# A change to a kernel

A Trainium2 kernel in raw Bass. Each change is traced through the code before it is run; then its result is given, and at the end why.

## The inputs

The reference program's inputs, by name, type and shape:

~~~text
x: float32 [10000, 512]
src: int32 [20000]
dst: int32 [20000]
L0_gnn_W1: float32 [512, 1024]
L0_gnn_att_src1: float32 [4, 256]
L0_gnn_att_dst1: float32 [4, 256]
L0_gnn_b1: float32 [1024]
L0_gnn_W2: float32 [1024, 1024]
L0_gnn_att_src2: float32 [4, 256]
L0_gnn_att_dst2: float32 [4, 256]
L0_gnn_b2: float32 [1024]
L0_gnn_fcW: float32 [1024, 512]
L0_gnn_fcb: float32 [512]
L0_ffn_gate_w: float32 [1, 512, 8]
L0_ffn_experts: float32 [8, 512, 512]
~~~

## The kernel

This version passes the check below. Parts that the changes do not touch are left out, as marked.

~~~python
from contextlib import ExitStack
import concourse.bass as bass
from concourse import mybir
F32 = mybir.dt.float32
F32R = mybir.dt.float32r
BF16 = mybir.dt.bfloat16
I32 = mybir.dt.int32
ALU = mybir.AluOpType
ACT = mybir.ActivationFunctionType
AX = mybir.AxisListType.X
P = 128
N = 10000
E = 20000
D = 512
HEADS, HID = 4, 256
H = HEADS * HID
KD, KH = D // P, H // P
NT = (N + P - 1) // P
LAST = N - (NT - 1) * P
# ... lines 20 to 25 left out
C0, C1 = 128, 32
SLOPE = 0.2
BIG = 1e30
EXPERTS = 8
# ... lines 30 to 41 left out
    def early(self, lag):
        return isinstance(self.n, int) and self.n < lag
def steps(eng, body, before, after=0, tiles=NT):
# ... lines 45 to 56 left out
def gnn_ffn_kernel(nc, x, src, dst, W1, att_src1, att_dst1, b1, W2, att_src2, att_dst2, b2, fcW, fcb,
                   gate_w, experts, out):
    ctx = ExitStack()
    with ctx:
        def sb(name, shape, dt=F32):
            return ctx.enter_context(nc.sbuf_tensor(name, shape, dt))
        def sem(name):
            return ctx.enter_context(nc.semaphore(name))
# ... lines 65 to 70 left out
        ps = [ctx.enter_context(nc.psum_tensor(f"ps{n}", [P, 1024], F32)) for n in range(4)]
        ident = sb("ident", [P, P])
        ones = sb("ones", [P, P])
        before = sb("before", [P, P])
        tile_base = sb("tile_base", [P, TT])
        node_id = sb("node_id", [P, TT])
        iota = sb("iota", [P, P])
# ... lines 78 to 85 stand in the diff
            return gat_weights.enter_context(nc.sbuf_tensor(name, shape, dt))
        wA_hi = sbw("wA_hi", [P, KD * H], F32R)
        wA_lo = sbw("wA_lo", [P, KD * H], F32R)
        wB_hi = sbw("wB_hi", [P, KH * H], F32R)
        wB_lo = sbw("wB_lo", [P, KH * H], F32R)
        early = ExitStack()
# ... lines 92 to 135 left out
        w_in = [sem("w_in0"), sem("w_in1")]
        w_hi_done = sem("w_hi_done")
        w_lo_done = sem("w_lo_done")
# ... lines 139 to 163 left out
        def sbg(name, shape, dt=F32):
            return gat.enter_context(nc.sbuf_tensor(name, shape, dt))
# ... lines 166 to 172 left out
        near_h = [sbg(f"near_h{c}", [P, 2, H]) for c in range(2)]
        diag = [sbg("diag0", [P, HEADS, C0]), sbg("diag1", [P, HEADS, C1])]
# ... lines 175 to 193 stand in the diff
        act_lo = sbg("act_lo", [P, H], F32R)
        result = sbg("result", [P, 2, H])
        bias_row = sbg("bias_row", [P, H])
        m_ix = sbg("m_ix", [P, 2], I32)
        m_row = sbg("m_row", [P, P, 2], I32)
# ... lines 199 to 208 left out
        x_h = sbg("x_h", [P, H])
        x_hot_t = sbg("x_hot_t", [P, P])
        x_hot = sbg("x_hot", [P, P])
# ... lines 212 to 218 stand in the diff
        xT = sbg("xT", [P, D])
# ... lines 220 to 228 stand in the diff
                def s(name):
                    return sem(f"{name}_{n}")
# ... lines 231 to 235 left out
                self.diag_ready = s("diag_ready")
                self.spread = s("spread")
# ... lines 238 to 243 stand in the diff
                self.denom_read = s("denom_read")
                self.gathered_ready = s("gathered_ready")
# ... lines 246 to 268 left out
        x_again_got = sem("x_again_got")
        x_plus_ready = sem("x_plus_ready")
        var_ready = sem("var_ready")
# ... lines 272 to 353 left out
        W_PIECES = [(W1, 0, p) for p in range(2)] + [(W2, 1, p) for p in range(4)]
        def w_view(w, piece):
            return w.rearrange("(k p) n -> p k n", p=P)[:, 2 * piece:2 * piece + 2, :]
        def more_chunks(eng, t, body):
            count = eng.value_load(table[0:1, 1, bass.ds(t.n, 1)], min_val=0, max_val=E // P + 1)
            with eng.If(count > 0):
                before_it = eng.value_load(table[0:1, 2, bass.ds(t.n, 1)], min_val=0, max_val=E // P + 1)
                with eng.Fori(0, count) as j:
                    body(before_it + j, j)
        @block.sync
        def _(sp):
# ... lines 365 to 368 left out
            for n, (w, layer, piece) in enumerate(W_PIECES):
                if n >= 2:
                    sp.wait_ge(w_hi_done, n - 1)
                    sp.wait_ge(w_lo_done, n - 1)
                sp.dma_start(stage[:, n % 2, :].rearrange("p (k n) -> p k n", k=2), w_view(w, piece)).then_inc(w_in[n % 2], 16)
                if piece == 0:
                    if layer == 1:
                        sp.wait_ge(w_lo_done, 2)
                    for m, a in enumerate(((att_src1, att_dst1), (att_src2, att_dst2))[layer]):
                        sp.dma_start(att_vec[:, m, :], a.rearrange("(o h) c -> o (h c)", o=1).to_broadcast((P, H))).then_inc(att_in[layer], 16)
            def store_h1(t):
# ... lines 380 to 383 left out
                sp.dma_start(h_rows[0][bass.ds(t.n * P, P), :], h_out[:, t.s, :]).then_inc(h1_stored[t.s], 16)
            def load_x(t):
# ... lines 386 to 389 left out
                rows = P if not (isinstance(t.n, int) and t.n == NT - 1) else LAST
                sp.dma_start(x_in[0:rows, t.s, :], x[bass.ds(t.n * P, rows), :]).then_inc(x_got[t.s], 16)
# ... lines 392 to 395 left out
            sp.dma_start(att_rows[0].rearrange("(t p) a -> p t a", p=P), att[0][:, 0:NT, :]).then_inc(att_stored, 16)
            for n in range(2):
                sp.wait_ge(h1_stored[n], 16 * ((NT + 1 - n) // 2))
            sp.wait_ge(att_stored, 16)
            sp.sem_inc(phase, 1)
# ... lines 401 to 413 stand in the diff
                    if t is None:
                        return
                    first = sp.value_load(table[0:1, 0, bass.ds(t.n, 1)], min_val=0, max_val=E)
                    if not t.early(2):
                        sp.wait_ge(L.max_ready, t.n - 1)
                    rows = packed[bass.ds(first, 2 * P), :]
                    sp.dma_start(ix[:, t.s, :, :], rows.rearrange("(c p) w -> p c w", p=P)).then_inc(L.listed[t.s], 16)
                    sp.dma_start(dst_row[:, t.s, :, :].rearrange("p e w -> p (e w)"),
                                 packed[bass.ds(first, C0 + C1), :].rearrange("(o e) w -> o (e w)", o=1).to_broadcast((P, 2 * (C0 + C1)))).then_inc(L.listed[t.s], 16)
                def own_rows(t):
                    if t is None:
                        return
                    if not t.early(2):
                        sp.wait_ge(L.gathered_ready, t.n - 1)
                    sp.dma_start(own[:, t.s, :], h_rows[n][bass.ds(t.n * P, P), :]).then_inc(L.own_got[t.s], 16)
                def x_rows(t):
# ... lines 430 to 440 stand in the diff
                    def body(v, j):
                        first = sp.value_load(table[0:1, 0, bass.ds(t.n, 1)], min_val=0, max_val=E)
                        start = nc.s_assert_within(first + j * P + (C0 + C1), 0, E + P, skip_runtime_bounds_check_because="a tile's chunks end at most a chunk past the last edge")
                        rows = packed[bass.ds(start, P), :]
                        sp.wait_ge(used, v + 1)
                        sp.dma_start(to[0][:], rows).then_inc(listed, 16)
                        sp.dma_start(to[1][:].rearrange("p e w -> p (e w)"),
                                     rows.rearrange("(o e) w -> o (e w)", o=1).to_broadcast((P, 2 * P))).then_inc(listed, 16)
                    more_chunks(sp, t, body)
                def store(t):
                    if t is None:
                        return
                    if n == 0:
                        sp.wait_ge(L.copied, 2 * (t.n + 1))
                        sp.dma_start(h_rows[1][bass.ds(t.n * P, P), :], result[:, t.s, :]).then_inc(L.stored[t.s], 16)
                    else:
                        sp.wait_ge(xn2_ready, t.n + 1)
                        rows = P if not (isinstance(t.n, int) and t.n == NT - 1) else LAST
# ... lines 459 to 468 stand in the diff
                for m in range(2):
                    sp.wait_ge(L.stored[m], 16 * (n + 1) * ((NT + 1 - m) // 2))
                if n == 0:
                    sp.wait_ge(L.extra_read, NT)
                    sp.dma_start(att_rows[1].rearrange("(t p) a -> p t a", p=P), att[1][:, 0:NT, :]).then_inc(att_stored, 16)
# ... lines 474 to 485 left out
        def _(pool):
# ... lines 487 to 510 left out
            def scatter(k, c, wait):
# ... lines 512 to 515 left out
                pool.tensor_copy(pos_col[:, slot, :], e_pos[:, bass.ds(2 * k + c, 1)]).then_inc(col_copied, 1)
                pool.tensor_copy(row_col[:, slot, :], e_row[:, bass.ds(2 * k + c, 1), :].rearrange("p o w -> p (o w)")).then_inc(col_copied, 1)
# ... lines 518 to 532 left out
            for m in range(2):
                pool.memset(near_h[m][:], 0.0)
            pool.memset(near_att[:], 0.0)
            pool.memset(hot_t[:], 0.0)
            pool.memset(m_att[:], 0.0)
# ... lines 538 to 544 stand in the diff
                def fetch(to, rows_of, index, got):
                    pool.indirect_dma_start(out=to, out_offset=None, in_=rows_of,
                                            in_offset=bass.IndirectOffsetOnAxis(ap=index, axis=0),
                                            bounds_check=nodes_end, oob_is_err=False).then_inc(got, 16)
                def spread_diag(to, terms, rows):
                    one = ident[0:rows, 0:to.shape[2]].rearrange("p (o e) -> p o e", o=1).to_broadcast((rows, HEADS, to.shape[2]))
                    return pool.tensor_tensor(to[0:rows, :, :], one, terms.rearrange("p (h o) -> p h o", o=1).to_broadcast((rows, HEADS, to.shape[2])), ALU.mult)
                def gathers(t):
                    if t is None:
                        return
                    if not t.early(2):
                        pool.wait_ge(L.msg_ready, t.n - 1)
                        pool.sem_inc(passed, 1)
                    pool.wait_ge(L.src_ready, t.n + 1)
                    pool.sem_inc(passed, 1)
                    fetch(near_att[:, t.s, 0, :], att_rows[n], src_ok[:, t.s, 0, :], L.att_got[t.s])
                    fetch(near_att[0:C1, t.s, 1, :], att_rows[n], src_ok[0:C1, t.s, 1, :], L.att_got[t.s])
                    fetch(near_h[0][:, t.s, :], h_rows[n], src_ok[:, t.s, 0, :], L.h_got[t.s])
                    fetch(near_h[1][0:C1, t.s, :], h_rows[n], src_ok[0:C1, t.s, 1, :], L.h_got[t.s])
                def diagonals(t):
                    if t is None:
                        return
                    pool.wait_ge(L.att_got[t.s], 32 * (t.h + 1))
                    if not t.early(1):
                        pool.wait_ge(L.spread, t.n)
                    pool.sem_inc(passed, 1)
                    spread_diag(diag[0], near_att[:, t.s, 0, 0:HEADS], C0)
                    spread_diag(diag[1], near_att[0:C1, t.s, 1, 0:HEADS], C1)
                    pool.sem_inc(passed, 1)
                    pool.engine_nop().then_inc(L.diag_ready, 1)
                def own_messages(t):
# ... lines 576 to 582 stand in the diff
                    pool.tensor_tensor(own_msg[:].rearrange("p (h c) -> p h c", h=HEADS), own[:, t.s, :].rearrange("p (h c) -> p h c", h=HEADS),
                                       weight_own[:, t.s, :].rearrange("p (h o) -> p h o", o=1).to_broadcast((P, HEADS, HID)), ALU.mult).then_inc(L.own_ready, 1)
                def m_body(v, j):
# ... lines 586 to 596 left out
                def plus(t):
# ... lines 598 to 609 stand in the diff
                    pool.wait_ge(var_ready, t.n + 1)
# ... lines 611 to 625 stand in the diff
            gat_layer(0, layers[0])
# ... lines 627 to 640 left out
            for e in range(EXPERTS):
                pool.wait_ge(ew_hi_done, e + 1)
                pool.tensor_tensor(ew_lo[:, e, :, :], ew_in[:, e % 2, :, :], ew_hi[:, e, :, :].bitcast(F32), ALU.subtract).then_inc(ew_lo_done, 1)
# ... lines 644 to 656 left out
            def add(t):
                if t is None:
                    return
                pool.wait_ge(y_ready, t.n + 1)
                pool.wait_ge(add_ready, t.n + 1)
                if not t.early(1):
                    pool.wait_ge(added, 16 * t.n)
                pool.sem_inc(passed, 1)
                pool.indirect_dma_start(out=out, out_offset=bass.IndirectOffsetOnAxis(ap=add_at[:, t.s, :], axis=0),
                                        in_=y_tok[:, t.s, :], in_offset=None, bounds_check=tokens_end, oob_is_err=True,
                                        compute_op=ALU.add).then_inc(added, 16)
# ... lines 668 to 672 left out
        def _(act):
            for n, (w, layer, piece) in enumerate(W_PIECES):
                act.wait_ge(w_in[n % 2], 16 * (n // 2 + 1))
                hi = (wA_hi, wB_hi)[layer]
                act.activation(hi[:, piece * 2048:(piece + 1) * 2048], stage[:, n % 2, :], ACT.Copy).then_inc(w_hi_done, 1)
# ... lines 678 to 683 left out
            def high(t):
# ... lines 685 to 689 left out
                act.activation(xT_hi[:, t.s, :], ps[1][:, t.s * 512:t.s * 512 + 512], ACT.Copy).then_inc(xhi_ready, 1)
            def left(t):
# ... lines 692 to 696 left out
                act.activation(h_out[:, t.s, 0:512], ps[2 * t.s][:, 0:512], ACT.Copy).then_inc(h1_left, 1)
# ... lines 698 to 701 left out
            steps(act, step, 2, 1)
# ... lines 703 to 710 stand in the diff
                        act.activation(to[0:rows, m * HID:(m + 1) * HID], h[0:rows, m * HID:(m + 1) * HID], ACT.Copy, scale=w[0:rows, m:m + 1])
# ... lines 712 to 724 left out
                def copy_out(t, half):
                    if t is None or n == 1:
                        return
                    act.wait_ge((L.first_done, L.second_done)[half], t.n + 1)
                    if half == 0 and not t.early(2):
                        act.wait_ge(L.stored[t.s], 16 * t.h)
                    act.activation(result[:, t.s, half * 512:half * 512 + 512], ps[0][:, half * 512:half * 512 + 512], ACT.Copy).then_inc(L.copied, 1)
                def messages(t):
                    if t is None:
                        return
                    act.wait_ge(L.e_ready, t.n + 1)
                    act.wait_ge(L.h_got[t.s], 32 * (t.h + 1))
                    if not t.early(1):
                        act.wait_ge(L.summed, t.n)
                    act.activation(weight_own[:, t.s, :], e_own[:, t.s, :], ACT.Exp)
                    for c in range(2):
# ... lines 741 to 749 stand in the diff
                    act.wait_ge(xn2_turned, t.n + 1)
                    if not t.early(1):
# ... lines 752 to 763 stand in the diff
                act.wait_ge(phase, 10 + 5 * n)
# ... lines 765 to 769 left out
            def split(e):
                act.wait_ge(ew_got[e % 2], 16 * (e // 2 + 1))
                act.activation(ew_hi[:, e, :, :], ew_in[:, e % 2, :, :], ACT.Copy).then_inc(ew_hi_done, 1)
# ... lines 773 to 787 left out
            def high(t):
# ... lines 789 to 793 left out
                act.activation(tT_hi[:, t.s, :], ps[1][:, t.s * 512:t.s * 512 + 512], ACT.Copy).then_inc(tok_hi, 1)
            def scale(t):
# ... lines 796 to 803 left out
                act.activation(y_tok[:, t.s, :], ps[2 * t.s][:, 0:512], ACT.Copy, scale=factor[:, bass.ds(t.n, 1), :].rearrange("p o w -> p (o w)")).then_inc(y_ready, 1)
# ... lines 805 to 809 left out
        def _(pe):
# ... lines 811 to 830 left out
            def products(t):
# ... lines 832 to 837 left out
                if t.early(1):
                    pe.wait_ge(w_lo_done, 2)
                    pe.wait_ge(w_hi_done, 2)
                o = ps[2 * t.s]
                for half in range(2):
                    for k in range(KD):
                        w = slice(k * H + half * 512, k * H + half * 512 + 512)
                        a = slice(k * P, (k + 1) * P)
                        cols = o[:, half * 512:half * 512 + 512]
# ... lines 847 to 849 left out
                cols = ps[3][:, 512:520]
# ... lines 851 to 865 left out
            pe.matmul(ps[3][:, 512:512 + TT], ones[:], other_count[:], start=True, stop=True).then_inc(parts_summed, 1)
# ... lines 867 to 874 stand in the diff
                pe.sem_inc(L.x_used, 1)
                def turn(t):
                    if t is None:
                        return
                    pe.wait_ge(L.gathered_ready, t.n + 1)
                    if not t.early(1):
                        pe.wait_ge(L.lo_ready, t.n)
# ... lines 882 to 916 stand in the diff
                    def m_body(v, j):
                        pe.wait_ge(L.m_diag_ready, v + 1)
                        pe.matmul(ps[3][:, 0:512], ones[:], m_diag[:].rearrange("p h e -> p (h e)"), start=True, stop=True).then_inc(L.m_spread, 1)
                    more_chunks(pe, t, m_body)
                def at_edges(t):
# ... lines 922 to 927 stand in the diff
                def product(t, part, after):
                    if t is None:
                        return
                    if part == 0:
                        pe.wait_ge(L.lo_ready, t.n + 1)
                        if not t.early(1):
                            pe.wait_ge(L.copied, 2 * t.n if n == 0 else t.n)
                    blocks = range(KH) if n == 0 else range(part * KH // 2, (part + 1) * KH // 2)
                    half = part if n == 0 else 0
                    cols = ps[0][:, half * 512:half * 512 + 512]
# ... lines 938 to 943 left out
                    if n == 0 and part == 1:
                        if after is not None:
                            pe.wait_ge(L.e_ready, after.n + 1)
                        else:
                            pe.wait_ge(L.denom_read, NT)
# ... lines 949 to 963 left out
                def gate_product(t, after):
# ... lines 965 to 967 left out
                    if after is not None:
                        pe.wait_ge(L.e_ready, after.n + 1)
                    else:
                        pe.wait_ge(L.denom_read, NT)
                    if not t.early(1):
                        pe.wait_ge(L.extra_read, t.n)
                    for k in range(KD):
                        mm = pe.matmul(ps[3][:, 544:552], xT[:, k * P:(k + 1) * P], gate_cols[:, k, :], start=(k == 0), stop=(k == KD - 1))
# ... lines 976 to 983 stand in the diff
                    gate_turn(s(-1))
# ... lines 985 to 1034 left out
            def product(t):
# ... lines 1036 to 1041 left out
                cols = ps[2 * t.s][:, 0:512]
# ... lines 1043 to 1054 left out
        def _(dve):
# ... lines 1056 to 1077 left out
            for n, (w, layer, piece) in enumerate(W_PIECES):
                hi, lo = ((wA_hi, wA_lo), (wB_hi, wB_lo))[layer]
                cols = slice(piece * 2048, (piece + 1) * 2048)
                dve.wait_ge(w_in[n % 2], 16 * (n // 2 + 1))
# ... lines 1082 to 1093 left out
                dve.wait_ge(w_hi_done, n + 1)
                dve.tensor_tensor(lo[:, cols], stage[:, n % 2, :], hi[:, cols].bitcast(F32), ALU.subtract)
                dve.drain().then_inc(w_lo_done, 1)
# ... lines 1097 to 1114 left out
            def normalise(t):
# ... lines 1116 to 1130 left out
                dve.tensor_scalar(x_norm[:, t.s, :], x_in[:, t.s, :], ln_mv[:, t.s, 0:1], ln_rstd[:, t.s, 0:1],
                                  ALU.subtract, ALU.mult).then_inc(xn_ready, 1)
            def low(t):
# ... lines 1134 to 1136 left out
                dve.tensor_tensor(xT_lo[:, t.s, :], ps[1][:, t.s * 512:t.s * 512 + 512], xT_hi[:, t.s, :].bitcast(F32),
                                  ALU.subtract).then_inc(xlo_ready, 1)
# ... lines 1139 to 1171 left out
            dve.tensor_tensor(table[:, 2, :], loops_scan[:], loops_f[:], ALU.subtract)
            dve.drain().then_inc(table_done, 1)
# ... lines 1174 to 1181 stand in the diff
                dve.sem_inc(L.m_used, 1)
                dve.wait_ge(bias_in, 16 * (n + 1))
                def low(t):
# ... lines 1185 to 1187 left out
                    dve.scalar_tensor_tensor(act_lo[:], ps[1][:], 0.0, act_hi[:].bitcast(F32), ALU.max, ALU.subtract).then_inc(L.lo_ready, 1)
                def leaky(to, a):
                    dve.scalar_tensor_tensor(to, a, SLOPE, a, ALU.mult, ALU.max)
                def sources(t):
                    if t is None:
                        return
                    dve.wait_ge(L.listed[t.s], 32 * (t.h + 1))
                    dve.tensor_scalar(at_tile[:, t.s, :], ix[:, t.s, :, :].bitcast(F32)[:, :, 1], tile_base[:, bass.ds(t.n, 1)], None, ALU.subtract)
                    dve.drain()
                    dve.tensor_scalar(off_tile[:, t.s, :], at_tile[:, t.s, :], float(P), float(NOWHERE), ALU.is_ge, ALU.mult)
# ... lines 1198 to 1203 stand in the diff
                    dve.tensor_scalar(hot[:, t.s, :], iota[:], at_tile[:, t.s, 0:1], None, ALU.is_equal)
                    dve.tensor_scalar(hot1[0:C1, t.s, :], iota[0:C1, :], at_tile[0:C1, t.s, 1:2], None, ALU.is_equal)
                    dve.tensor_scalar(hot_t[:, 0:C0 + C1], dst_row[:, t.s, :, :].bitcast(F32)[:, :, 1], node_id[:, bass.ds(t.n, 1)], None, ALU.is_equal)
                    dve.drain()
                    dve.tensor_scalar(miss[:], hot_t[:, 0:C0 + C1], 1.0, BIG, ALU.subtract, ALU.mult)
                    dve.drain()
                def highest(t):
                    if t is None:
                        return
                    dve.wait_ge(L.spread, t.n + 1)
# ... lines 1214 to 1220 stand in the diff
                    dve.tensor_tensor(top[:], top[:], mine[:, 0:HEADS], ALU.max)
                    dve.drain()
                    def m_body(v, j):
                        dve.wait_ge(L.m_listed, 32 * (v + 1))
                        dve.tensor_scalar(m_small[:, 0:1], m_ix[:].bitcast(F32)[:, 1:2], tile_base[:, bass.ds(t.n, 1)], None, ALU.subtract)
                        dve.tensor_scalar(m_miss[:], m_row[:].bitcast(F32)[:, :, 1], node_id[:, bass.ds(t.n, 1)], None, ALU.is_equal)
                        dve.drain()
                        dve.tensor_scalar(m_small[:, 1:2], m_small[:, 0:1], float(P), float(NOWHERE), ALU.is_ge, ALU.mult)
                        dve.tensor_scalar(m_miss[:], m_miss[:], 1.0, BIG, ALU.subtract, ALU.mult)
                        dve.drain()
                        dve.tensor_tensor(m_src[:], m_ix[:, 0:1], m_small[:, 1:2], ALU.add).then_inc(L.m_src_ready, 1)
                        dve.wait_ge(L.m_spread, v + 1)
                        dve.tensor_tensor(seen[:, :, 0:P], ps[3][:, 0:512].rearrange("p (h e) -> p h e", h=HEADS),
                                          m_miss[:].rearrange("p (o e) -> p o e", o=1).to_broadcast((P, HEADS, P)), ALU.add)
                        dve.drain()
                        dve.tensor_reduce(m_top[:], seen[:, :, 0:P], AX, ALU.max)
                        dve.drain()
                        dve.tensor_tensor(top[:], top[:], m_top[:], ALU.max)
                        dve.drain().then_inc(L.m_used, 1)
                    more_chunks(dve, t, m_body)
                    dve.tensor_tensor(e_own[:, t.s, :], mine[:, 0:HEADS], mine[:, HEADS:2 * HEADS], ALU.add)
                    dve.tensor_tensor(top[:], top[:], mine[:, HEADS:2 * HEADS], ALU.add)
                    dve.tensor_copy(maxima[:, HEADS:2 * HEADS], mine[:, HEADS:2 * HEADS])
                    dve.drain()
                    leaky(maxima[:, 0:HEADS], top[:])
                    leaky(e_own[:, t.s, :], e_own[:, t.s, :])
                    dve.drain()
                    dve.tensor_tensor(e_own[:, t.s, :], e_own[:, t.s, :], maxima[:, 0:HEADS], ALU.subtract)
                    dve.drain().then_inc(L.max_ready, 1)
                def exponents(t):
# ... lines 1251 to 1264 stand in the diff
                        dve.tensor_scalar(x_small[:, 0:1], x_ix[:].bitcast(F32)[:, 1:2], tile_base[:, bass.ds(t.n, 1)], None, ALU.subtract)
                        dve.tensor_scalar(x_hot_t[:], x_row[:].bitcast(F32)[:, :, 1], node_id[:, bass.ds(t.n, 1)], None, ALU.is_equal)
                        dve.drain()
                        dve.tensor_scalar(x_hot[:], iota[:], x_small[:, 0:1], None, ALU.is_equal)
# ... lines 1269 to 1273 left out
                        dve.wait_ge(L.x_at_edges, v + 1)
# ... lines 1275 to 1279 left out
                        dve.tensor_tensor(x_e[:], x_e[:], ps[3][:, 0:HEADS], ALU.subtract).then_inc(L.x_e_ready, 1)
                    return x_body
                def denominators(t):
                    if t is None:
                        return
                    dve.wait_ge(L.summed, t.n + 1)
                    dve.scalar_tensor_tensor(denom[:], ps[3][:, 512:512 + HEADS], 1e-16, weight_own[:, t.s, :], ALU.add, ALU.add).then_inc(L.denom_read, 1)
                def gather(t):
                    if t is None:
                        return
# ... lines 1290 to 1302 stand in the diff
                        return
                    dve.wait_ge(L.second_done, t.n + 1)
                    dve.tensor_copy(att[1][:, bass.ds(t.n, 1), :].rearrange("p o a -> p (o a)"), ps[3][:, 536:544]).then_inc(L.extra_read, 1)
                def gate_terms(t):
# ... lines 1307 to 1309 left out
                    dve.tensor_copy(gates[:, bass.ds(t.n, 1), :].rearrange("p o a -> p (o a)"), ps[3][:, 544:552]).then_inc(L.extra_read, 1)
                def residual(t):
# ... lines 1312 to 1314 left out
                    dve.wait_ge(x_plus_ready, t.n + 1)
# ... lines 1316 to 1318 left out
                    dve.tensor_tensor(result[:, t.s, 0:D], ps[0][:, 0:D], x_plus[:], ALU.add).then_inc(L.copied, 1)
                def moments(t):
                    if t is None or n == 0:
                        return
                    dve.drain()
                    dve.bn_stats(ln2[:, 0:6], result[:, t.s, 0:D])
                    dve.drain()
                    dve.bn_aggr(ln2[:, 6:8], ln2[:, 0:6])
                    dve.drain()
                    dve.tensor_scalar(ln2[:, 8:9], ln2[:, 7:8], EPS_LN, None, ALU.add).then_inc(var_ready, 1)
                def normalise2(t):
# ... lines 1330 to 1340 left out
                    dve.tensor_scalar(result[:, t.s, D:2 * D], result[:, t.s, 0:D], ln2[:, 6:7], ln2[:, 11:12], ALU.subtract, ALU.mult)
                    dve.drain().then_inc(xn2_ready, 1)
                def step(s):
# ... lines 1344 to 1360 stand in the diff
            gat_layer(0, layers[0])
            gat_layer(1, layers[1])
            dve.wait_ge(consts, 3)
            dve.tensor_scalar(work[:], gates[:], GATE_MIN, None, ALU.max)
# ... lines 1365 to 1375 left out
            for i in range(SINKHORN_ITERS):
# ... lines 1377 to 1384 left out
                dve.tensor_tensor(work[:], logp[:], by_expert(col_a[:]), ALU.subtract).then_inc(to_log, 1)
# ... lines 1386 to 1394 left out
                dve.tensor_tensor(work[:], logp[:], by_token(row_a[:]), ALU.subtract).then_inc(to_log, 1)
# ... lines 1396 to 1500 left out
            def fetch_index(t):
# ... lines 1502 to 1505 left out
                dve.tensor_copy(fetch_at[:, t.s, :], token[:, bass.ds(t.n, 1), :].rearrange("p o w -> p (o w)")).then_inc(fetch_ready, 1)
            def add_index(t):
# ... lines 1508 to 1511 left out
                dve.tensor_copy(add_at[:, t.s, :], token[:, bass.ds(t.n, 1), :].rearrange("p o w -> p (o w)")).then_inc(add_ready, 1)
            def low(t):
# ... lines 1514 to 1516 left out
                dve.tensor_tensor(tT_lo[:, t.s, :], ps[1][:, t.s * 512:t.s * 512 + 512], tT_hi[:, t.s, :].bitcast(F32), ALU.subtract).then_inc(tok_lo, 1)
# ... lines 1518 to 1543 left out
~~~

## The check

Each version is built for the chip and then run in the instruction-level simulator with its race detector on. The run must end, and the outputs must be finite and agree with the reference within bounds. A version can fail by a data race, a semaphore race, a deadlock, NaN or inf, wrong values, a read of memory that it has not written, or a refusal by the build. The simulator fills memory that was never written with NaN and refuses most reads of bytes that still belong to an earlier tile.

## Change 1, to the kernel above

~~~diff
--- before.py
+++ after.py
@@ -78,8 +78,8 @@
         wa_hi = [sb(f"wa{n}_hi", [P, k, 2 * HEADS], F32R) for n, k in ((1, KD), (2, KH))]
         wa_lo = [sb(f"wa{n}_lo", [P, k, 2 * HEADS], F32R) for n, k in ((1, KD), (2, KH))]
         att = [sb(f"att{n}", [P, TT, 2 * HEADS]) for n in (1, 2)]
+        gates = att[0][:, 0:NT, :]
         self_count = sb("self_count", [P, TT])
-        gates = sb("gates", [P, NT, EXPERTS])
         table = sb("table", [1, 3, TT], I32)
         gat_weights = ExitStack()
         def sbw(name, shape, dt=F32):
@@ -175,19 +175,20 @@
         hot_t = sbg("hot_t", [P, 2 * P])
         miss = sbg("miss", [P, C0 + C1])
         seen = sbg("seen", [P, HEADS, C0 + C1])
-        hot = sbg("hot", [P, 2, P])
-        hot1 = sbg("hot1", [P, 2, P])
+        hot = sbg("hot", [P, 2, P], F32R)
+        hot1 = sbg("hot1", [P, 2, P], F32R)
         top = sbg("top", [P, HEADS])
         m_top = sbg("m_top", [P, HEADS])
+        x_maxima = sbg("x_maxima", [P, 2 * HEADS])
         maxima = sbg("maxima", [P, 2 * HEADS])
         e_in = sbg("e_in", [P, 2, HEADS])
         e_own = sbg("e_own", [P, 2, HEADS])
         weight = sbg("weight", [P, 2, HEADS])
         weight_own = sbg("weight_own", [P, 2, HEADS])
-        message = [sbg(f"message{c}", [P, H]) for c in range(2)]
+        msg_hi = [sbg(f"msg{c}_hi", [P, H], F32R) for c in range(2)]
+        msg_lo = [sbg(f"msg{c}_lo", [P, H], F32R) for c in range(2)]
         own = sbg("own", [P, 2, H])
         own_msg = sbg("own_msg", [P, H])
-        total = sbg("total", [P, H])
         denom = sbg("denom", [P, HEADS])
         gathered = sbg("gathered", [P, H])
         act_hi = sbg("act_hi", [P, H], F32R)
@@ -212,7 +213,6 @@
         x_e = sbg("x_e", [P, HEADS])
         x_weight = sbg("x_weight", [P, HEADS])
         x_msg = sbg("x_msg", [P, H])
-        x_again = sbg("x_again", [P, D])
         fcb_row = sbg("fcb_row", [P, D])
         x_plus = sbg("x_plus", [P, D])
         ln2 = sbg("ln2", [P, 16])
@@ -220,9 +220,6 @@
         gate_cols = sbg("gate_cols", [P, KD, EXPERTS])
         half_neg = sbg("half_neg", [P, 1])
         phase = sem("phase")
-        fc_in = [sem("fc_in0"), sem("fc_in1")]
-        fc_hi = sem("fc_hi")
-        fc_lo = sem("fc_lo")
         small_in = sem("small_in")
         class Layer:
             def __init__(self, n):
@@ -238,6 +235,8 @@
                 self.max_ready = s("max_ready")
                 self.at_edges = s("at_edges")
                 self.e_ready = s("e_ready")
+                self.seen_read = s("seen_read")
+                self.weighed = s("weighed")
                 self.msg_ready = s("msg_ready")
                 self.own_ready = s("own_ready")
                 self.summed = s("summed")
@@ -401,13 +400,13 @@
             sp.wait_ge(phase, 5)
             for n in range(4):
                 if n >= 2:
-                    sp.wait_ge(fc_hi, n - 1)
-                    sp.wait_ge(fc_lo, n - 1)
+                    sp.wait_ge(w_hi_done, len(W_PIECES) + n - 1)
+                    sp.wait_ge(w_lo_done, len(W_PIECES) + n - 1)
                 sp.dma_start(own[:, n % 2, :].rearrange("p (k n) -> p k n", k=2),
-                             fcW.rearrange("(k p) n -> p k n", p=P)[:, 2 * n:2 * n + 2, :]).then_inc(fc_in[n % 2], 16)
+                             fcW.rearrange("(k p) n -> p k n", p=P)[:, 2 * n:2 * n + 2, :]).then_inc(w_in[n % 2], 16)
             sp.dma_start(fcb_row[:], fcb.rearrange("(o n) -> o n", o=1).to_broadcast((P, D))).then_inc(small_in, 16)
             sp.dma_start(gate_cols[:], gate_w[0].rearrange("(k p) e -> p k e", p=P)).then_inc(small_in, 16)
-            sp.wait_ge(fc_lo, 4)
+            sp.wait_ge(w_lo_done, len(W_PIECES) + 4)
             def gat_layer(n, L):
                 sp.dma_start(bias_row[:], (b1, b2)[n].rearrange("(o n) -> o n", o=1).to_broadcast((P, H))).then_inc(bias_in, 16)
                 def lists(t):
@@ -430,11 +429,11 @@
                     if t is None or n == 0:
                         return
                     if not t.early(1):
-                        sp.wait_ge(x_plus_ready, t.n)
-                    elif t.early(1):
+                        sp.wait_ge(L.copied, t.n)
+                    else:
                         sp.wait_ge(consts, 2)
                     rows = P if not (isinstance(t.n, int) and t.n == NT - 1) else LAST
-                    sp.dma_start(x_again[0:rows, :], x[bass.ds(t.n * P, rows), :]).then_inc(x_again_got, 16)
+                    sp.dma_start(x_plus[0:rows, :], x[bass.ds(t.n * P, rows), :]).then_inc(x_again_got, 16)
                 def more_lists(t, to, listed, used):
                     if t is None:
                         return
@@ -459,10 +458,10 @@
                         sp.dma_start(out[bass.ds(t.n * P, rows), :], result[0:rows, t.s, 0:D]).then_inc(L.stored[t.s], 16)
                         sp.dma_start(xn_rows[bass.ds(t.n * P, rows), :], result[0:rows, t.s, D:2 * D]).then_inc(L.stored[t.s], 16)
                 def step(s):
+                    more_lists(s(2), (m_ix, m_row), L.m_listed, L.m_used)
                     more_lists(s(1), (x_ix, x_row), L.x_listed, L.x_used)
-                    more_lists(s(2), (m_ix, m_row), L.m_listed, L.m_used)
+                    x_rows(s(0))
                     own_rows(s(2))
-                    x_rows(s(1))
                     store(s(-1))
                     lists(s(4))
                 steps(sp, step, 4, 1)
@@ -538,7 +537,7 @@
             pool.memset(x_att[:], 0.0)
             pool.memset(x_h[:], 0.0)
             pool.memset(half_neg[:], -0.5)
-            pool.memset(x_again[:], 0.0)
+            pool.memset(x_plus[:], 0.0)
             pool.drain().then_inc(consts, 1)
             nodes_end = pool.to_reg(NPAD - 1)
             def gat_layer(n, L):
@@ -576,7 +575,7 @@
                     if t is None:
                         return
                     pool.wait_ge(L.own_got[t.s], 16 * (t.h + 1))
-                    pool.wait_ge(L.msg_ready, t.n + 1)
+                    pool.wait_ge(L.weighed, 2 * t.n + 1)
                     if not t.early(1):
                         pool.wait_ge(L.gathered_ready, t.n)
                     pool.sem_inc(passed, 1)
@@ -598,12 +597,10 @@
                     if t is None or n == 0:
                         return
                     pool.wait_ge(x_again_got, 16 * (t.n + 1))
-                    if not t.early(1):
-                        pool.wait_ge(var_ready, t.n)
-                    else:
+                    if t.early(1):
                         pool.wait_ge(small_in, 32)
                     pool.sem_inc(passed, 1)
-                    pool.tensor_tensor(x_plus[:], x_again[:], fcb_row[:], ALU.add).then_inc(x_plus_ready, 1)
+                    pool.tensor_tensor(x_plus[:], x_plus[:], fcb_row[:], ALU.add).then_inc(x_plus_ready, 1)
                 def power(t):
                     if t is None or n == 0:
                         return
@@ -611,15 +608,15 @@
                     pool.sem_inc(passed, 1)
                     pool.tensor_tensor(ln2[:, 9:10], ln2[:, 8:9], half_neg[:], ALU.pow).then_inc(pow_ready, 1)
                 def step(s):
+                    own_messages(s(1))
+                    power(s(-1))
+                    if s(2) is not None:
+                        more_chunks(pool, s(2), m_body)
                     if s(1) is not None:
                         more_chunks(pool, s(1), x_body)
-                    diagonals(s(2))
-                    if s(2) is not None:
-                        more_chunks(pool, s(2), m_body)
-                    power(s(-1))
-                    own_messages(s(1))
+                    gathers(s(3))
                     plus(s(0))
-                    gathers(s(3))
+                    diagonals(s(3))
                 steps(pool, step, 3, 1)
                 pool.drain().then_inc(phase, 1)
                 pool.wait_ge(phase, 10 + 5 * n)
@@ -703,8 +700,8 @@
             act.drain().then_inc(phase, 1)
             act.wait_ge(phase, 5)
             for n in range(4):
-                act.wait_ge(fc_in[n % 2], 16 * (n // 2 + 1))
-                act.activation(wA_hi[:, n * 1024:(n + 1) * 1024], own[:, n % 2, :], ACT.Copy).then_inc(fc_hi, 1)
+                act.wait_ge(w_in[n % 2], 16 * (len(W_PIECES) // 2 + n // 2 + 1))
+                act.activation(wA_hi[:, n * 1024:(n + 1) * 1024], own[:, n % 2, :], ACT.Copy).then_inc(w_hi_done, 1)
             def gat_layer(n, L):
                 def by_head(to, rows, h, w):
                     for m in range(HEADS):
@@ -741,9 +738,10 @@
                         act.activation(weight[:, c, :], e_in[:, c, :], ACT.Exp, bias=drop[:, t.s, c:c + 1])
                     act.drain()
                     act.activation(weight_own[:, t.s, :], weight_own[:, t.s, :], ACT.Copy, scale=self_count[:, bass.ds(t.n, 1)])
-                    by_head(message[0], C0, near_h[0][:, t.s, :], weight[:, 0, :])
-                    by_head(message[1], C1, near_h[1][:, t.s, :], weight[:, 1, :])
-                    act.drain().then_inc(L.msg_ready, 1)
+                    by_head(msg_hi[0], C0, near_h[0][:, t.s, :], weight[:, 0, :])
+                    act.drain().then_inc(L.weighed, 1)
+                    by_head(msg_hi[1], C1, near_h[1][:, t.s, :], weight[:, 1, :])
+                    act.drain().then_inc(L.weighed, 1)
                 def gate_input(t):
                     if t is None or n == 0:
                         return
@@ -752,12 +750,12 @@
                         act.wait_ge(gates_done, t.n)
                     act.activation(xT[:], ps[0][:, 512:1024], ACT.Copy).then_inc(xT_ready, 1)
                 def step(s):
+                    copy_out(s(-1), 1)
+                    gate_input(s(-2))
                     high(s(0))
                     if s(1) is not None:
                         more_chunks(act, s(1), x_body)
-                    copy_out(s(-1), 1)
                     copy_out(s(0), 0)
-                    gate_input(s(-2))
                     messages(s(2))
                 steps(act, step, 2, 2)
                 act.drain().then_inc(phase, 1)
@@ -867,8 +865,8 @@
             pe.drain().then_inc(phase, 1)
             pe.wait_ge(phase, 5)
             pe.wait_ge(consts, 2)
-            pe.wait_ge(fc_hi, 4)
-            pe.wait_ge(fc_lo, 4)
+            pe.wait_ge(w_hi_done, len(W_PIECES) + 4)
+            pe.wait_ge(w_lo_done, len(W_PIECES) + 4)
             def gat_layer(n, L):
                 w_hi, w_lo = ((wB_hi, wB_lo), (wA_hi, wA_lo))[n]
                 width = (H, D)[n]
@@ -882,35 +880,38 @@
                     for k in range(KH):
                         mm = pe.transpose(ps[1][:, k * P:(k + 1) * P], gathered[:, k * P:(k + 1) * P], ident[:])
                     mm.then_inc(L.turned, 1)
-                def add(rows, one_hot, msg, w, start, stop):
-                    for half in range(2):
-                        pe.matmul(ps[2][:, half * 512:half * 512 + 512], one_hot, msg[0:rows, half * 512:half * 512 + 512], start=start, stop=stop)
-                    return pe.matmul(ps[3][:, 512:512 + HEADS], one_hot, w, start=start, stop=stop)
-                def sums(t):
+                def sums(t, after):
                     if t is None:
                         return
                     pe.wait_ge(L.msg_ready, t.n + 1)
-                    if not t.early(1):
-                        pe.wait_ge(L.gathered_ready, t.n)
-                    if not t.early(2):
-                        if n == 0:
-                            pe.wait_ge(L.extra_read, t.n - 1)
-                        elif not t.early(4):
-                            pe.wait_ge(L.extra_read, t.n - 3)
-                    add(C0, hot[:, t.s, :], message[0], weight[:, 0, :], True, False)
+                    def add(parts, one_hot, msgs, start, stop):
+                        for half in range(2):
+                            for i, msg in enumerate(msgs):
+                                pe.matmul(ps[2][:, half * 512:half * 512 + 512], one_hot, msg[0:parts, half * 512:half * 512 + 512],
+                                          start=start and i == 0, stop=stop and i == len(msgs) - 1)
+                    add(C0, hot[:, t.s, :], (msg_hi[0], msg_lo[0]), True, False)
+                    if after is not None:
+                        pe.wait_ge(L.seen_read, after.n + 1)
+                    by_node = ps[3][:, 512:512 + HEADS]
+                    pe.matmul(by_node, hot[:, t.s, :].bitcast(F32), weight[:, 0, :], start=True, stop=False)
                     def x_body(v, j):
                         pe.wait_ge(L.x_src_ready, v + 1)
-                        pe.matmul(ps[3][:, 0:2 * HEADS], x_hot_t[:], maxima[:], start=True, stop=True).then_inc(L.x_at_edges, 1)
+                        pe.matmul(ps[3][:, 0:2 * HEADS], x_hot_t[:], x_maxima[:], start=True, stop=True).then_inc(L.x_at_edges, 1)
                         pe.wait_ge(L.x_msg_ready, v + 1)
-                        add(P, x_hot[:], x_msg, x_weight[:], False, False).then_inc(L.x_used, 1)
+                        add(P, x_hot[:], (x_msg,), False, False)
+                        pe.matmul(by_node, x_hot[:], x_weight[:], start=False, stop=False).then_inc(L.x_used, 1)
                     more_chunks(pe, t, x_body)
-                    add(C1, hot1[0:C1, t.s, :], message[1], weight[0:C1, 1, :], False, True).then_inc(L.summed, 1)
-                def spread(t, before_t):
+                    add(C1, hot1[0:C1, t.s, :], (msg_hi[1], msg_lo[1]), False, True)
+                    pe.matmul(by_node, hot1[0:C1, t.s, :].bitcast(F32), weight[0:C1, 1, :], start=False, stop=True).then_inc(L.summed, 1)
+                def spread(t):
                     if t is None:
                         return
                     pe.wait_ge(L.diag_ready, t.n + 1)
                     if not t.early(1):
-                        pe.wait_ge(L.denom_read, t.n)
+                        pe.wait_ge(L.e_ready, t.n)
+                    lag = (3, 5)[n]
+                    if not t.early(lag):
+                        pe.wait_ge(L.extra_read, t.n - lag + 1)
                     pe.matmul(ps[3][:, 0:512], ones[:], diag[0][:].rearrange("p h e -> p (h e)"), start=True, stop=True)
                     pe.matmul(ps[3][:, 640:640 + HEADS * C1], ones[0:C1, :], diag[1][0:C1, :, :].rearrange("p h e -> p (h e)"),
                               start=True, stop=True).then_inc(L.spread, 1)
@@ -922,6 +923,8 @@
                     if t is None:
                         return
                     pe.wait_ge(L.max_ready, t.n + 1)
+                    if not t.early(1):
+                        pe.wait_ge(L.denom_read, t.n)
                     for c in range(2):
                         mm = pe.matmul(ps[3][:, 520 + 8 * c:528 + 8 * c], hot_t[:, c * P:(c + 1) * P], maxima[:], start=True, stop=True)
                     mm.then_inc(L.at_edges, 1)
@@ -976,8 +979,8 @@
                     mm.then_inc(gates_done, 1)
                 def step(s):
                     turn(s(0))
-                    sums(s(1))
-                    spread(s(2), s(1))
+                    spread(s(2))
+                    sums(s(1), s(2))
                     product(s(0), 0, None)
                     at_edges(s(2))
                     product(s(0), 1, s(2))
@@ -1174,8 +1177,8 @@
             dve.drain().then_inc(phase, 1)
             dve.wait_ge(phase, 5)
             for n in range(4):
-                dve.wait_ge(fc_hi, n + 1)
-                dve.tensor_tensor(wA_lo[:, n * 1024:(n + 1) * 1024], own[:, n % 2, :], wA_hi[:, n * 1024:(n + 1) * 1024].bitcast(F32), ALU.subtract).then_inc(fc_lo, 1)
+                dve.wait_ge(w_hi_done, len(W_PIECES) + n + 1)
+                dve.tensor_tensor(wA_lo[:, n * 1024:(n + 1) * 1024], own[:, n % 2, :], wA_hi[:, n * 1024:(n + 1) * 1024].bitcast(F32), ALU.subtract).then_inc(w_lo_done, 1)
             dve.wait_ge(small_in, 32)
             dve.wait_ge(consts, 2)
             def gat_layer(n, L):
@@ -1198,6 +1201,10 @@
                     dve.tensor_scalar(drop[:, t.s, :], at_tile[:, t.s, :], float(P), -BIG, ALU.is_ge, ALU.mult)
                     dve.drain()
                     dve.tensor_tensor(src_ok[:, t.s, :, :].rearrange("p c o -> p (c o)"), ix[:, t.s, :, 0], off_tile[:, t.s, :], ALU.add).then_inc(L.src_ready, 1)
+                def keep_maxima(t):
+                    if t is None:
+                        return
+                    dve.tensor_copy(x_maxima[:], maxima[:])
                 def masks(t):
                     if t is None:
                         return
@@ -1214,7 +1221,7 @@
                     for a, b, bank in ((0, C0, ps[3][:, 0:512]), (C0, C0 + C1, ps[3][:, 640:640 + HEADS * C1])):
                         dve.tensor_tensor(seen[:, :, a:b], bank.rearrange("p (h e) -> p h e", h=HEADS),
                                           miss[:, a:b].rearrange("p (o e) -> p o e", o=1).to_broadcast((P, HEADS, b - a)), ALU.add)
-                    dve.drain()
+                    dve.drain().then_inc(L.seen_read, 1)
                     dve.tensor_reduce(top[:], seen[:], AX, ALU.max)
                     dve.drain()
                     mine = att[n][:, bass.ds(t.n, 1), :].rearrange("p o a -> p (o a)")
@@ -1251,14 +1258,22 @@
                     if t is None:
                         return
                     dve.wait_ge(L.at_edges, t.n + 1)
-                    if not t.early(1):
-                        dve.wait_ge(L.msg_ready, t.n)
                     at = ps[3][:, 520:536].rearrange("p (c a) -> p c a", c=2)
                     dve.tensor_tensor(e_in[:], near_att[:, t.s, :, 0:HEADS], at[:, :, HEADS:2 * HEADS], ALU.add)
                     dve.drain()
                     leaky(e_in[:], e_in[:])
                     dve.drain()
                     dve.tensor_tensor(e_in[:], e_in[:], at[:, :, 0:HEADS], ALU.subtract).then_inc(L.e_ready, 1)
+                def low_messages(t):
+                    if t is None:
+                        return
+                    for c, rows in ((0, C0), (1, C1)):
+                        dve.wait_ge(L.weighed, 2 * t.n + 1 + c)
+                        for m in range(HEADS):
+                            cols = slice(m * HID, (m + 1) * HID)
+                            dve.scalar_tensor_tensor(msg_lo[c][0:rows, cols], near_h[c][0:rows, t.s, cols], weight[0:rows, c, m:m + 1],
+                                                     msg_hi[c][0:rows, cols].bitcast(F32), ALU.mult, ALU.subtract)
+                    dve.drain().then_inc(L.msg_ready, 1)
                 def x_body_of(t):
                     def x_body(v, j):
                         dve.wait_ge(L.x_listed, 32 * (v + 1))
@@ -1290,13 +1305,13 @@
                     dve.drain()
                     dve.wait_ge(L.own_ready, t.n + 1)
                     dve.reciprocal(denom[:], denom[:])
-                    dve.tensor_tensor(total[:], ps[2][:], own_msg[:], ALU.add)
+                    dve.tensor_tensor(own_msg[:], ps[2][:], own_msg[:], ALU.add)
                     dve.drain()
                     if not t.early(1):
                         dve.wait_ge(L.turned, t.n)
                     for m in range(HEADS):
                         c = slice(m * HID, (m + 1) * HID)
-                        dve.scalar_tensor_tensor(gathered[:, c], total[:, c], denom[:, m:m + 1], bias_row[:, c], ALU.mult, ALU.add)
+                        dve.scalar_tensor_tensor(gathered[:, c], own_msg[:, c], denom[:, m:m + 1], bias_row[:, c], ALU.mult, ALU.add)
                     dve.drain().then_inc(L.gathered_ready, 1)
                 def terms(t):
                     if t is None or n == 1:
@@ -1344,17 +1359,19 @@
                     terms(s(-1))
                     gate_terms(s(-3))
                     residual(s(-1))
+                    keep_maxima(s(1))
+                    sources(s(3))
+                    masks(s(2))
+                    moments(s(-1))
                     low(s(0))
+                    highest(s(2))
                     if s(1) is not None:
                         more_chunks(dve, s(1), x_body_of(s(1)))
                     denominators(s(1))
-                    masks(s(2))
-                    highest(s(2))
-                    moments(s(-1))
                     gather(s(1))
+                    exponents(s(2))
                     normalise2(s(-1))
-                    exponents(s(2))
-                    sources(s(3))
+                    low_messages(s(2))
                 steps(dve, step, 3, 3)
                 dve.drain().then_inc(phase, 1)
                 dve.wait_ge(phase, 10 + 5 * n)
~~~

### Trace

1. The diff, hunk by hunk.
 - `gates` becomes a view of `att[0]`.
 - `hot`, `hot1` become F32R; `x_maxima` is new; `message` becomes `msg_hi`/`msg_lo`; `total`, `x_again` go.
 - Semaphores `fc_in`, `fc_hi`, `fc_lo` fold into `w_in`, `w_hi_done`, `w_lo_done`; `seen_read`, `weighed` are new per layer.
 - SP: `fcW` counts offset by `len(W_PIECES)`; `x` loads straight into `x_plus`; list order changes.
 - Pool: memset target, `own_messages` wait, in-place `plus`, step order.
 - ACT: fc waits, two `weighed` increments, step order.
 - PE: `sums` split over ps[2] and ps[3][:, 512:516], its two waits removed; `spread` gains `e_ready` and `extra_read`; `at_edges` gains `denom_read`; `spread` precedes `sums`.
 - DVE: `keep_maxima`, `low_messages`, `seen_read`, in-place `own_msg`, no `msg_ready` wait in `exponents`, new step order.

2. Space and semaphores. Outer: 79·8·4 = 2528 bytes per partition go. Inner: four messages of 4096 replace two (+8192), `total` −4096, `x_again` −2048, `x_maxima` +32, so +2080. The sum falls by 448. Four semaphores leave, four arrive.

3. `gates` on `att[0]`: widths are 2·HEADS = 8 and EXPERTS = 8. Its writer is `gate_terms` in layer 1; its old readers are `highest` in layer 0 and the store to `att_rows[0]`, for which SP does `sp.wait_ge(att_stored, 16)` before raising `phase`. The layers are separated by `phase`. No overlap.

4. Fold of the fc counts. Six pieces leave each `w_in` at 48. ACT waits 16·(3+0+1) = 64 for n=0 and 80 for n=2. SP, before n=2, waits 6+1 on both done counters, so the slot of `own` is free and the earlier increment has been consumed. PE waits 10. The numbers agree.

5. `x_plus` in place. Does the DMA overwrite a value `residual` still needs? `sp.wait_ge(L.copied, t.n)` covers the residual of tile t−1; Pool then waits `x_again_got`, and DVE waits `x_plus_ready`. For the last tile, rows beyond LAST hold old finite data and are not stored. The `var_ready` wait that left is replaced by this chain.

6. Message buffers. At step i ACT `messages` handles tile i+2 after `act.wait_ge(L.summed, t.n)`, so PE has finished with `msg_hi` and `weight` of i+1. DVE writes `msg_lo` after `denominators(i+1)` has waited on `summed`. `e_in` lost its `msg_ready` wait, but `low_messages(i+1)` at step i−1 waited for `weighed` 2(i+1)+2, after ACT's second drain. `near_h` and `near_att` slots are refilled after `msg_ready`, which now follows both readers. `own_messages` waits for 2t+1, raised by a drain behind the `weight_own` scale. These close.

7. Operand types. `hot` F32R pairs with F32R `msg_hi`/`msg_lo`; the sums for `by_node` use `.bitcast(F32)` with F32 weights; `x_hot` and `x_msg` are both F32. High plus low restores the precision.

8. `x_maxima`: `keep_maxima(s(1))` copies what `highest(i+1)` wrote and drained in the previous step. Its PE readers of tile i finished, since DVE waited for `x_at_edges`. `maxima` is rewritten later in the step, after the copy and intervening drains.

9. Deadlock question with the new orders. SP, Pool, PE and DVE all take the m chunks of i+2 before the x chunks of i+1. PE `spread(i+2)` needs `diagonals(i+2)` from Pool step i−1 and `exponents(i+1)` from DVE step i−1. `diagonals(i+3)` needs `spread(i+2)`, issued at PE step i. `sums(i+1)` needs `seen_read` i+3, raised in `highest(i+2)` before its m loop. `power(i-1)` needs `moments(i-1)`, which DVE reaches before `highest`. No cycle in the printed lines.

10. ps[2] reuse. `sums` lost `gathered_ready`, t.n. At step i its tile is i+1, and `turn(s(0))` earlier in that step waits for `gathered_ready` i+1. Covered, the last tile included.

11. ps[3] upper bank, columns 512 to 1023. It holds `by_node` 512:516, edges 520:536, layer 0 extras 536:544, gates 544:552, spread 640:768. The Trainium skill states that a TensorE write and a VectorE read of one bank and quadrant collide even at disjoint columns. So each `by_node` write must follow DVE's read of the extras. The old `sums` waited `extra_read` ≥ t.n−1 (layer 0). The new wait is in `spread`: tile t+1, lag 3, `extra_read` ≥ t−1. For tile 2 at step 1, `spread(3)` waits for 1, meaning `terms(0)`. A middle tile 40: `spread(41)` waits for 39, meaning `terms(38)`. Equal to the old bound.

12. What of the last tile, 78? Its `sums` runs at step 77, where `s(2)` would be tile 79, hence None, as the `else: pe.wait_ge(L.denom_read, NT)` branches expect. `spread(None)` returns at once and `after is not None` is false, so neither `extra_read` nor `seen_read` is awaited. The needed bound is `extra_read` ≥ 77, i.e. `terms(76)`, which DVE runs at the start of step 77.

13. Does another PE wait imply it? `turn(77)` needs `gathered_ready` 78, from `gather(77)` in DVE step 76, and `lo_ready` 77, from `low(76)` in step 76. `sums(78)` needs `msg_ready` 79, from `low_messages(78)`, the last item of DVE step 76. All precede `terms(76)`. Then `pe.matmul(by_node, ..., start=True, stop=False)` writes the bank, while DVE does `tensor_copy(..., ps[3][:, 536:544])` after only `second_done` 77, raised by PE in step 76. Neither waits for the other. The ps[2] matmuls in front give DVE time, but no order.

14. Layer 1 has the same hole: `gate_terms(74)` at DVE step 77 reads 544:552 with no tie to `by_node` of tile 78.

15. Other bank uses: `at_edges` follows `denom_read`; the x chunks write the lower bank after `x_src_ready`, past `highest`; product part 1 follows `e_ready` or `denom_read`. These hold.

16. Forecast: slots, counts and queues hold; the wait moved from `sums` to `spread` vanishes for the final tile, leaving a PE write and a DVE read of one ps[3] bank unordered. A race report is expected. The doubt is whether the detector judges this pair by order or by actual overlap in time.

Verdict before the run: it fails with a data race (chance of passing: 34 in 100).

### Result

The version failed with a data race.

~~~text
PsumBankConflict: PSUM bank conflict (core 0): DVE READ(ps3) and the earlier PE WRITE(ps3) both use PSUM bank 7, partitions 0-31, and nothing orders them: the earlier instruction is PE instruction #10591 and engine DVE is only synchronized with PE instructions through #10578.
Prior Instruction I-10320 :  PE Matmult out=[dt.float32@ps3_set+512:[[1024, 128], [1, 4]]] in=[dt.float32@weight_set:[[8, 128], [1, 4]], dt.float32@hot_set:[[256, 128], [1, 128]]] start_tensor_calc=True stop_tensor_calc=False tile_size=(128, 128) tile_position=(0, 0) 
Current Instruction I-15476 : DVE TensorCopy wait:S[second_done_1]>=77 out=[dt.float32@att2_set+608:[[672, 128], [1, 8]]] in=[dt.float32@ps3_set+536:[[1024, 128], [1, 8]]]  update:S[extra_read_1]++1
~~~

## Trying a fix

Steps 12 and 13 found this, and step 14 the layer 1 twin. I-15476 is `terms(76)`: column 608 is 8·76, `second_done_1` is 77. I-10320 fits the `by_node` start of tile 78, slot 0. The missing bounds are `extra_read` 77 and 75, due before `by_node`.

~~~diff
--- before.py
+++ after.py
@@ -893,4 +893,6 @@
                     if after is not None:
                         pe.wait_ge(L.seen_read, after.n + 1)
+                    else:
+                        pe.wait_ge(L.extra_read, NT - (2, 4)[n])
                     by_node = ps[3][:, 512:512 + HEADS]
                     pe.matmul(by_node, hot[:, t.s, :].bitcast(F32), weight[:, 0, :], start=True, stop=False)
~~~

With `after` None, PE waits for `terms(76)` in layer 0 and `gate_terms(74)` in layer 1 before the last `by_node`. Both reads open DVE step 77 and need only products of earlier steps, so no cycle appears. Later bank writes follow `lo_ready`, which also follows those reads. No space or count changes. The remaining risk is a later fault hidden by this one, in the left-out gate or chunk lines. Chance of passing: 80 in 100.

The patched version passed the check.

The run confirms that the wait in the `else` orders the reported pair; the patched version was not run on a chip. It cures the fault and keeps the change. In each layer it holds the last tile's `by_node` matmuls until that layer's read is done, while the `ps[2]` matmuls of `add(C0, ...)` stay ahead of the wait. The head of `sums` would do too. The layer 1 bound was not tested alone.

## Why change 1 failed

The deciding rule, from the Trainium skill's page on PSUM, is that two engines in one bank and quadrant must be ordered even at disjoint columns. Before the change `pe.wait_ge(L.extra_read, t.n - 1)`, and `t.n - 3` in layer 1, stood in `sums` itself, so the last tile had them too. On a chip the two would collide whenever they overlap in time; no run shows it there.

The trace in hindsight. The forecast of a race was right, and the pair reported is the one traced. Steps 12 and 13 decided it, and they hold. Step 14 put a like hole in layer 1 at `gate_terms(74)`; its waits are partly left out and no failing run shows it, but the patched version closes it with `extra_read` 75. Steps 13 and 15 also lean on left-out lines for where `second_done` and `x_src_ready` are raised. The result settles the closing doubt of step 16: the checker judges this pair by order, reporting that "nothing orders them".

To carry over. When a wait moves from one stage of a pipeline to a stage that handles a later tile, check the last tiles, where that later stage has no tile and returns before its wait; two engines, here PE and DVE, that use one PSUM bank in the same quadrant still need an order at disjoint columns.
